# A change to a kernel

A Trainium2 kernel in raw Bass. Each change is traced through the code before it is run; then its result is given, and at the end why.

## The kernel

This version passes the check below. Parts that the changes do not touch are left out, as marked.

~~~python
import numpy as np
import concourse.bass as bass
from concourse import mybir
from contextlib import ExitStack
F32 = mybir.dt.float32
F16 = mybir.dt.float16
U32 = mybir.dt.uint32
ALU = mybir.AluOpType
ACT = mybir.ActivationFunctionType
AX_X = mybir.AxisListType.X
B, S, D = 16, 112, 256
M = 375
KC = 125
NJ = M // KC
H, HD = 16, 16
C2 = D // 128
PAIRS = H // 2
GT, GI = 4, 4
# ... lines 19 to 31 stand in the diff
QG = 4
NG = B // QG
PE_ORDER = "R R V C C V R C V C R V C R S C R C W C W R C R C T A A C C M O A A"
DVE_ORDER = "max q max q max q max max max normalise max max split copy residual"
# ... lines 36 to 43 left out
def wait_from(eng, sem, value):
    if not isinstance(value, int) or value > 0:
        eng.wait_ge(sem, value)
class Chain:
    def __init__(self, eng, sem):
        self.eng, self.sem, self.base, self.i, self.per, self.k = eng, sem, 0, None, 0, 0
# ... lines 50 to 55 left out
    def link(self, ins):
        ins.then_inc(self.sem, 1)
        self.k += 1
        if self.i is None:
            self.base += 1
            self.k = 0
            self.eng.wait_ge(self.sem, self.base)
        else:
            self.eng.wait_ge(self.sem, self.i * self.per + (self.base + self.k))
class Tally:
    def __init__(self, eng, name):
# ... lines 67 to 76 stand in the diff
            return ctx.enter_context(nc.sbuf_tensor(name, shape, dt))
        def sem(name):
            return ctx.enter_context(nc.semaphore(name))
        kscr = nc.dram_tensor("kscr", (B, C2, 128, 2, M), F16, kind="Internal").ap()
        qscr = nc.dram_tensor("qscr", (B, C2, 128, 2, S), F16, kind="Internal").ap()
        X = sb("X", [S, B * D])
# ... lines 83 to 91 left out
        ctx_sb = [sb(f"ctx{p}", [128, C2, M]) for p in (0, 1)]
# ... lines 93 to 99 left out
        ksp = [sb(f"ksp{p}", [128, C2, 2, M], F16) for p in (0, 1)]
        qsp = [sb(f"qsp{p}", [128, C2, 2, S], F16) for p in (0, 1)]
        Kp = sb("Kp", [128, NR * PAIRS * M], F16)
# ... lines 103 to 112 left out
        On = sb("On", [128, C2, S])
        xT2 = sb("xT2", [128, C2, B * S])
        wc_sb = sb("wc_sb", [128, C2, ET])
        eb_sb = sb("eb_sb", [128, ET])
# ... lines 117 to 124 stand in the diff
        used1 = sb("used1", [1, ER])
        words = sb("words", [1, 2])
        iw = sb("iw", [1, 2], U32)
        mask = sb("mask", [1, 1], U32)
# ... lines 129 to 131 left out
        NX, NH = D // 16, FI // 16
        amx, amh, rcx, rch = (sb(n, [128, k]) for n, k in (("amx", NX), ("amh", NH), ("rcx", NX), ("rch", NH)))
        scx, sch = ([sb(f"{n}{p}", [128, k]) for p in (0, 1)] for n, k in (("scx", NX), ("sch", NH)))
        spare = Pr[0][:, :, :, :].rearrange("r j h q -> r (j h q)")
# ... lines 136 to 148 stand in the diff
        qrx, qcx = (spare1[:, at + D * n:at + D * (n + 1)] for n in range(2))
        fgT, fuT = (spare[:, C2 * FI * n:C2 * FI * (n + 1)].rearrange("p (c o) -> p c o", c=C2) for n in (0, 1))
        fdT = spare[:, 2 * C2 * FI:2 * C2 * FI + 6 * D].rearrange("p (c o) -> p c o", c=6)
        xns = [spare[:, D * b:D * (b + 1)] for b in range(B)]
        xTs = [spare1[:, C2 * QG * S * g:C2 * QG * S * (g + 1)].rearrange("p (c n) -> p c n", c=C2) for g in range(NG)]
        qsps = xT2[:, :, :].rearrange("p c n -> p (c n)").bitcast(F16).rearrange(
            "p (g b c s q) -> p g b c s q", g=NG, b=QG, c=C2, s=2)
        qrw, qcw, qtw = (xT2[:, 0, 16 * NW16 * n:16 * NW16 * (n + 1)] for n in range(3))
        ps = ctx.enter_context(nc.psum_tensor("ps", [128, 8, 512], F32))
# ... lines 158 to 192 left out
        values_summed = sem("values_summed")
# ... lines 194 to 210 left out
        router_x_turned = sem("router_x_turned")
        router_xT_copied = sem("router_xT_copied")
        logits_ready = sem("logits_ready")
        logits_shifted = sem("logits_shifted")
# ... lines 215 to 222 stand in the diff
        first_gate_up_ready = sem("first_gate_up_ready")
        first_silu_ready = sem("first_silu_ready")
        first_gated = sem("first_gated")
        first_down_ready = sem("first_down_ready")
        first_added = sem("first_added")
        rest_gate_up_ready = sem("rest_gate_up_ready")
        rest_silu_ready = sem("rest_silu_ready")
        rest_gated = sem("rest_gated")
        rest_down_ready = sem("rest_down_ready")
        rest_added = sem("rest_added")
# ... lines 233 to 257 left out
        silu_table_loaded = sem("silu_table_loaded")
        block = ctx.enter_context(nc.Block())
        NW0, NW = 16 * 3, 16 * (4 + 7 + 3)
        def kslot(s):
# ... lines 262 to 267 stand in the diff
            return lambda e: word >> e & 1
        @block.sync
        def _(sp):
            for par in (0, 1):
                sp.sem_inc(split_stored[par], 16)
            def load_ctx(b, par):
                sp.dma_start(ctx_sb[par][:, :, :].rearrange("p c m -> p (c m)"),
                             ctxT[bass.ds(b, 1)].rearrange("b p n -> p (b n)")).then_inc(ctx_loaded[par], 16)
            def weight(dst, src, done):
                sp.dma_start(dst[:, :, :], src.rearrange("(c p) o -> p c o", p=128)).then_inc(done, 16)
            weight(wk[0], attn[0]["wk"], first_weights_loaded)
            load_ctx(0, 0)
            sp.dma_start(X[:, :], x).then_inc(x_loaded, 16)
            weight(wq[0], attn[0]["wq"], first_weights_loaded)
            sp.dma_start(bqk[0][:, :], attn[0]["bqk"]).then_inc(first_weights_loaded, 16)
            load_ctx(1, 1)
            for l in (0, 1):
                a = attn[l]
# ... lines 286 to 293 left out
            sp.dma_start(wc_sb[:, :, :], wc.rearrange("(c p) o -> p c o", p=128)).then_inc(weights_loaded, 16)
            sp.dma_start(eb_sb[:, :], ebias.partition_broadcast(128)).then_inc(weights_loaded, 16)
            sp.dma_start(pow_sb[:, :], powers).then_inc(weights_loaded, 16)
            for n, w in enumerate((fg, fu)):
# ... lines 298 to 300 left out
            sp.dma_start(fq[:, 12 * D:12 * D + 2 * FI].rearrange("p (t d) -> p t d", d=FI),
                         fd.rearrange("(t p) d -> p t d", p=128)).then_inc(ffn_weights_loaded, 16)
            def store_keys(b, n, par):
                for ready in (keys_high_ready, keys_low_ready):
                    sp.wait_ge(ready, n)
                sp.dma_start(kscr[bass.ds(b, 1)].rearrange("b c p s m -> p (b c) (s m)"),
                             ksp[par][:, :, :, :].rearrange("p c s m -> p c (s m)")).then_inc(split_stored[par], 16)
            def store_queries(b, n, par):
                for ready in (queries_high_ready, queries_low_ready):
                    sp.wait_ge(ready, n)
                sp.dma_start(qscr[bass.ds(b, 1)].rearrange("b c p s m -> p (b c) (s m)"),
                             qsp[par][:, :, :, :].rearrange("p c s m -> p c (s m)")).then_inc(split_stored[par], 16)
            for l in (0, 1):
                def load_values_ctx(b, par):
                    sp.dma_start(ctx_sb[par][:, :, :].rearrange("p c m -> p (c m)"), ctxT[b]).then_inc(
                        values_ctx_loaded[par], 16)
                def load_keys(b):
                    k0 = b % NR * PAIRS * M
                    for s in range(3):
                        kd = kscr[b, :, :, kslot(s)].rearrange("c (p r) m -> r (c p) m", r=32)
                        sp.dma_start(Kp[32 * s:32 * s + 32, k0:k0 + PAIRS * M].rearrange(
                            "r (p m) -> r p m", p=PAIRS), kd).then_inc(kq_loaded[b % NR], 16)
                def load_queries(b0, nb, done):
                    q0 = b0 % NR * PAIRS * 2 * S
                    for s in range(3):
                        for a in (0, 1):
                            qd = qscr[b0:b0 + nb, :, :, qslot(s)].rearrange("b c (p a r) m -> a r (b c p) m", a=2, r=HD)[a]
                            r0 = 32 * s + HD * a
                            sp.dma_start(Qz[r0:r0 + HD, q0:q0 + nb * PAIRS * 2 * S].rearrange(
                                "r (p a q) -> r p a q", p=nb * PAIRS, a=2)[:, :, a, :], qd).then_inc(done, 16)
# ... lines 331 to 344 left out
                if l == 0:
                    sp.wait_ge(keys_projected, 2)
                    load_ctx(2, 0)
                    with sp.Fori(0, B // 2 - 2) as i:
# ... lines 349 to 376 left out
                for b in range(B - 1):
# ... lines 378 to 384 left out
                            sp.wait_ge(group_stored, 16 * NG)
                        if l == 0 or b > 0:
                            load_kq(b + 3)
# ... lines 388 to 403 stand in the diff
                            load_ctx(i * 2 + (par + 3), 1 - par)
                            store_keys(i * 2 + par, i * 2 + (B + par + 2), par)
                    sp.wait_ge(keys_projected, 2 * B - 1)
# ... lines 407 to 412 left out
                    for b in range(NR):
                        load_keys(b)
                    sp.wait_ge(keys_projected, 2 * B)
# ... lines 416 to 421 stand in the diff
            with sp.Fori(0, B) as i:
                sp.wait_ge(ffn_added, i + 1)
                sp.dma_start(out[bass.ds(i, 1)].rearrange("b q d -> q (b d)"), X[:, bass.ds(i * D, D)]).then_inc(out_stored, 16)
            sp.wait_ge(out_stored, 16 * B)
        @block.gpsimd
        def _(pool):
# ... lines 428 to 445 left out
            def add_bias(l):
                pool.wait_ge(group_normalised if l else x_normalised, B)
                with pool.Fori(0, B) as i:
                    xb = X[:, bass.ds(i * D, D)]
                    nc.gpsimd.tensor_tensor(xb, xb, bo_sb[l][0:S, :], ALU.add).then_inc(bias_added, 1)
            pool.wait_ge(weights_loaded, NW)
            add_bias(0)
            def quantise_weights(b):
# ... lines 454 to 460 left out
                P.tensor_tensor(blocks(qrw), blocks(w0), spread(rcw[b % 2]), ALU.mult).then_inc(pool_link, 1)
                pool.wait_ge(pool_link, 7 * b + 1)
                P.tensor_tensor(qcw, qrw, qrw, ALU.mult).then_inc(pool_link, 1)
                pool.wait_ge(pool_link, 7 * b + 2)
                P.tensor_scalar(qtw, qcw, 4.0, 1.0, ALU.is_ge, ALU.add)
                P.tensor_scalar(qcw, qcw, 16.0, 1.0, ALU.is_ge, ALU.add).then_inc(pool_link, 1)
                pool.wait_ge(pool_link, 7 * b + 3)
                P.tensor_tensor(qcw, qcw, qtw, ALU.mult).then_inc(pool_link, 1)
                pool.wait_ge(pool_link, 7 * b + 4)
                P.tensor_scalar(qrw, qrw, PRED, None, ALU.mult)
                P.tensor_scalar(qcw, qcw, MAGIC, None, ALU.mult).then_inc(pool_link, 1)
                pool.wait_ge(pool_link, 7 * b + 5)
                P.tensor_tensor(qrw, qrw, qcw, ALU.add).then_inc(pool_link, 1)
# ... lines 474 to 476 left out
                P.tensor_tensor(blocks(w0), blocks(qrw), spread(scw[b % 2]), ALU.mult).then_inc(weights_quantised, 1)
            for b in range(B):
                quantise_weights(b)
            with pool.Fori(0, B // 2) as i:
# ... lines 481 to 486 left out
            def over(dst, src, factor, nb, done):
                blk = lambda t: t[0:S, 0:16 * nb].rearrange("p (b e) -> p b e", e=16)
                G.tensor_tensor(blk(dst), blk(src), factor[0:S, :].rearrange("p (b o) -> p b o", o=1).broadcast_to(
                    [S, nb, 16]), ALU.mult).then_inc(done, 1)
# ... lines 491 to 526 left out
        def _(pe):
            mm = nc.tensor.matmul
# ... lines 529 to 541 left out
            for l in (0, 1):
# ... lines 543 to 623 left out
                def sum_values(g, t):
# ... lines 625 to 634 left out
                    if t == GT - 1:
                        last.then_inc(values_summed, 1)
# ... lines 637 to 679 left out
                for b in range(-1, B):
# ... lines 681 to 686 left out
                    for step in ((PE_FRONT if l else PE_FIRST) if b < 0 else PE_ORDER).split():
# ... lines 688 to 702 left out
                        elif step == "M" and b < B - 1:
# ... lines 704 to 706 left out
                        elif step == "A":
# ... lines 708 to 719 left out
                if l == 0:
# ... lines 721 to 734 left out
                    def logits(b, par):
                        pe.wait_ge(router_xT_copied, b + 1)
                        for c in range(C2):
                            last = mm(psf[0:S, bass.ds(b * LGW + LG0, ET)], xT[par][:, c, :], wc_sb[:, c, :],
# ... lines 739 to 741 left out
                    with pe.Fori(0, B // 2 - 1) as i:
# ... lines 743 to 748 left out
                    with pe.Fori(0, 3) as i:
# ... lines 750 to 753 left out
                    mm(ps[0:1, 2, 0:ER], onecol[0:S, :], used[0:S, :], start=True, stop=True).then_inc(used_by_chunks, 1)
                    with pe.Fori(0, 2) as i:
                        for par in (0, 1):
                            project_keys(1, i * 2 + (B + par + 8), par, i * 16 + (after + 4 * 16))
                    in_rest = load_mask(pe)
                    with pe.Fori(0, 2) as i:
                        for par in (0, 1):
# ... lines 761 to 813 stand in the diff
                    pe.wait_ge(weights_copied, k - 1)
                for a, c, col in pieces:
                    if w < 2:
                        src, r, n = fq[0:FCH[a], (6 * w + a) * D + 128 * c:(6 * w + a) * D + 128 * c + 128], 128, FCH[a]
                    else:
                        at = 12 * D + a * FI + 128 * c
                        src, r, n = fq[:, at:at + FCH[c]], FCH[c], 128
# ... lines 821 to 828 left out
            def gate_or_up(w, bank, done):
                for half_ in (0, 1):
                    for c in range(C2):
                        last = mm(ps[0:S, bank + half_, 0:FI // 2], xqT[:, c, :],
                                  w[:, c, half_ * (FI // 2):(half_ + 1) * (FI // 2)],
                                  start=(c == 0), stop=(c == C2 - 1))
                last.then_inc(done, 1)
# ... lines 836 to 841 left out
            def ffn_down(i):
                pe.wait_ge(hqT_copied, i * 3 + 3)
                wait_from(pe, ffn_added, i)
                for c in range(6):
                    last = mm(ps[0:S, 7, 0:D], hT[0:FCH[c], c, :], fdT[0:FCH[c], c, :], start=(c == 0), stop=(c == 5))
# ... lines 847 to 866 left out
            with pe.Fori(0, B - 3) as i:
# ... lines 868 to 873 left out
        def _(act):
            A = nc.scalar.activation
# ... lines 876 to 886 left out
            for l in (0, 1):
# ... lines 888 to 892 left out
                def x_turned(g, par):
                    act.wait_ge(x_is_turned, g + 2)
                    A(xT[par][:, :, :].rearrange("p c q -> p (c q)"), ps[:, 6 + par, 0:C2 * S], ACT.Identity).then_inc(xT_copied, 1)
# ... lines 896 to 917 left out
                else:
                    for q in range(NG):
                        act.wait_ge(group_turned, q + 1)
                        t = 4 if q else 0
                        A(xTs[q], ps[:, t:t + 2, 0:QG * S], ACT.Copy).then_inc(group_xT_copied, 1)
# ... lines 923 to 928 left out
                def exps(g, k):
                    t, j = divmod(k, NJ)
                    act.wait_ge(col_scores_ready, g * NJ * GT + k + 1)
                    A(Pr[g % 2][0:KC, j, GI * t:GI * t + GI, :].rearrange("r h q -> r (h q)"),
                      ps[0:KC, 4 + k % 2, 0:GI * S], ACT.Exp, scale=scale).then_inc(exps_ready, 1)
                def values_out(g):
                    act.wait_ge(values_projected, 2 * g + 1)
                    A(Vx[g % 2][0:KC, 0:2, :, 0:HD],
                      ps[0:KC, 7, :].rearrange("r (j h d) -> r j h d", j=2, d=HD), ACT.Copy).then_inc(values_copied, 1)
                def last_values_out(g):
                    act.wait_ge(values_projected, 2 * g + 2)
                    A(Vx[g % 2][0:KC, 2, :, 0:HD], ps[0:KC, 7, 0:D].rearrange("r (h d) -> r h d", d=HD),
                      ACT.Copy).then_inc(values_copied, 1)
                def values_turned(g):
                    act.wait_ge(values_are_turned, g + 1)
                    for c in range(C2):
                        last = A(On[:, c, :], ps[:, 7, D + S * c:D + S * (c + 1)], ACT.Identity, bias=bv_sb[l][:, c:c + 1])
                    last.then_inc(values_biased, 1)
                def sums_out(g):
                    act.wait_ge(values_summed, g + 1)
                    A(Ot[:, :, :].rearrange("r t q -> r (t q)"), ps[:, 6, 0:GT * S], ACT.Copy).then_inc(sums_copied, 1)
# ... lines 950 to 965 left out
                if l == 0:
# ... lines 967 to 969 left out
                    with act.Fori(0, B // 2) as i:
                        for par in (0, 1):
# ... lines 972 to 974 left out
                            A(xT[par][:, :, :].rearrange("p c q -> p (c q)"), ps[:, par, 0:C2 * S], ACT.Copy).then_inc(router_xT_copied, 1)
                            for c in range(C2):
                                last = A(xT2[:, c, bass.ds((i * 2 + par) * S, S)], ps[:, par, c * S:(c + 1) * S], ACT.Copy)
                            last.then_inc(experts_xT_copied, 1)
                    act.wait_ge(logits_shifted, 1)
                    A(probs, probs, ACT.Exp).then_inc(router_exps_ready, 1)
                    with act.Fori(0, 5) as i:
# ... lines 982 to 984 left out
                    with act.Fori(0, 2) as i:
                        for par in (0, 1):
                            keys_high(1, i * 2 + (B + par + 12), i + 6, par)
                    rest_n = Tally(act, "act_rest")
                    A(warm[:, :], warm[:, :], ACT.Silu).then_inc(silu_table_loaded, 1)
                    act.wait_ge(silu_table_loaded, 1)
# ... lines 991 to 1007 stand in the diff
                if w < 2:
                    n = sum(FCH[a] for a, _, _ in pieces)
                    A((fgT, fuT)[w][:, c, 128 * a:128 * a + n], ps[:, k % 2, 0:n], ACT.Copy).then_inc(weights_copied, 1)
                else:
                    n, r = len(pieces) // 2, FCH[c]
                    A(fdT[0:r, c:c + n, :], ps[0:r, k % 2, 0:256 * n].rearrange("r (c o) -> r c o", o=D),
                      ACT.Copy).then_inc(weights_copied, 1)
            def xq_turned(i):
                act.wait_ge(xq_is_turned, i + 1)
                A(xqT[:, :, :].rearrange("p c q -> p (c q)"), ps[:, 4, 0:C2 * S], ACT.Copy).then_inc(xqT_copied, 1)
            def gate(i):
                act.wait_ge(ffn_gate_ready, i + 1)
                A(sg[0:S, :].rearrange("p (a b) -> p a b", a=2), ps[0:S, 0:2, 0:FI // 2], ACT.Silu).then_inc(ffn_silu_ready, 1)
            def h_turned(i):
                act.wait_ge(hq_is_turned, i + 1)
                A(hT[:, 0:3, :].rearrange("p c q -> p (c q)"), ps[:, 5, 0:3 * S], ACT.Copy).then_inc(hqT_copied, 1)
                A(hT[:, 3:5, :].rearrange("p c q -> p (c q)"), ps[:, 6, 0:2 * S], ACT.Copy).then_inc(hqT_copied, 1)
                A(hT[0:64, 5, :], ps[0:64, 6, 2 * S:3 * S], ACT.Copy).then_inc(hqT_copied, 1)
            xq_turned(0)
            gate(0)
            xq_turned(1)
            gate(1)
            xq_turned(2)
            with act.Fori(0, B - 3) as i:
                gate(i + 2)
                h_turned(i)
                xq_turned(i + 3)
            gate(B - 1)
# ... lines 1036 to 1038 left out
        def _(dve):
# ... lines 1040 to 1043 left out
            def norms(have_stats, b0=0, b1=B):
                if not have_stats:
                    for b in range(b0, b1):
                        last = V.bn_stats(stats[0:S, 6 * b:6 * b + 6], X[:, b * D:(b + 1) * D])
                    ch.link(last)
                for b in range(b0, b1):
                    last = V.bn_aggr(mv[0:S, 2 * b:2 * b + 2], stats[0:S, 6 * b:6 * b + 6])
                ch.link(last)
                mva = mv[0:S, 2 * b0:2 * b1].rearrange("p (b e) -> p b e", e=2)
                v, h, r = (a[0:S, b0:b1] for a in (var, nt, rstd))
                ch.link(V.tensor_scalar(v, mva[:, :, 1], EPS, None, ALU.add))
                ch.link(V.tensor_scalar(h.bitcast(U32), v.bitcast(U32), 1, None, ALU.logical_shift_right))
                ch.link(V.tensor_scalar(r.bitcast(U32), h.bitcast(U32), -1.0, float(0x5F3759DF), ALU.mult, ALU.add))
                for _ in range(3):
                    ch.link(V.scalar_tensor_tensor(h, r, -0.5, r, ALU.mult, ALU.mult))
                    ch.link(V.tensor_tensor(h, h, v, ALU.mult))
                    ch.link(V.scalar_tensor_tensor(r, h, 1.5, r, ALU.add, ALU.mult))
            def layer_norm(b, dst):
                return V.tensor_scalar(dst[0:S, :], X[:, bass.ds(b * D, D)], mv[0:S, bass.ds(b * 2, 1)],
                                       rstd[0:S, bass.ds(b, 1)], ALU.subtract, ALU.mult)
# ... lines 1064 to 1084 left out
            for l in (0, 1):
# ... lines 1086 to 1130 left out
                def split_maxima(g):
                    dve.wait_ge(row_maximum_taken, (g + 1) * PAIRS)
                    ch.link(V.tensor_scalar(mm16[0:S, 0:H], ext[0:S, :], -1.0, None, ALU.mult))
                    V.scalar_tensor_tensor(mm16[0:S, H:2 * H], ext[0:S, :], -1.0, mm16[0:S, 0:H],
                                           ALU.mult, ALU.subtract).then_inc(maxima_split, 1)
# ... lines 1136 to 1140 left out
                def normalise(g):
# ... lines 1142 to 1144 left out
                    V.tensor_tensor(Oq[0:S, :].rearrange("q (h d) -> q h d", d=HD), sums[:, :, 0:HD],
                                    den[0:S, :].rearrange("q (h o) -> q h o", o=1).broadcast_to([S, H, HD]),
                                    ALU.mult).then_inc(values_normalised, 1)
                def residual(g, b):
                    dve.wait_ge(bias_added, g + 1)
                    dve.wait_ge(out_projected, g + 1)
                    xb = X[:, b * D:(b + 1) * D]
                    V.tensor_tensor(xb, xb, ps[0:S, 7, 0:D], ALU.add).then_inc(residual_added, 1)
                    dve.wait_ge(residual_added, g + 1)
                    V.bn_stats(stats[0:S, b * 6:b * 6 + 6], xb).then_inc(stats_ready, 1)
# ... lines 1155 to 1195 left out
                if l == 0:
                    norms(True)
                    with dve.Fori(0, B // 2) as i:
# ... lines 1199 to 1202 left out
                    spread = lambda t: t.rearrange("q (b o) -> q b o", o=1).broadcast_to([S, B, ET])
                    lg = psf[0:S, LG0:LG0 + B * LGW].rearrange("q (b e) -> q b e", e=LGW)[:, :, 0:ET]
                    ch.link(V.tensor_reduce(top[0:S, :], lg, AX_X, ALU.max))
                    V.tensor_tensor(probs, lg, spread(top[0:S, :]), ALU.subtract).then_inc(logits_shifted, 1)
                    dve.wait_ge(router_exps_ready, 1)
                    ch.link(V.tensor_reduce(rsum[0:S, :], probs, AX_X, ALU.add))
                    ch.link(V.reciprocal(rsum[0:S, :], rsum[0:S, :]))
                    ch.link(V.tensor_tensor(probs, probs, spread(rsum[0:S, :]), ALU.mult))
                    ch.link(V.tensor_tensor(biased, probs, eb_sb[0:S, :].rearrange("q (o e) -> q o e", o=1).broadcast_to(
                        [S, B, ET]), ALU.add))
                    for b in range(B):
                        last = V.max(r8[0:S, 8 * b:8 * b + 8], biased[:, b, :])
                    ch.link(last)
                    least = r8[0:S, :].rearrange("q (b k) -> q b k", k=8)[:, :, TOPK - 1:TOPK].broadcast_to([S, B, ET])
                    ch.link(V.tensor_tensor(gt, biased, least, ALU.is_gt))
                    V.tensor_reduce(above[0:S, :], gt, AX_X, ALU.add)
                    ch.link(V.tensor_tensor(eq, biased, least, ALU.is_equal))
                    src, step = eq, 1
                    while step < ET:
                        dst = (cu, c2)[(step.bit_length() - 1) % 2]
                        V.tensor_copy(dst[:, :, 0:step], src[:, :, 0:step])
                        ch.link(V.tensor_tensor(dst[:, :, step:ET], src[:, :, step:ET], src[:, :, 0:ET - step], ALU.add))
                        src, step = dst, 2 * step
                    dst = c2 if src is cu else cu
                    ch.link(V.tensor_tensor(dst, src, spread(above[0:S, :]), ALU.add))
                    ch.link(V.scalar_tensor_tensor(eq, dst, float(TOPK), eq, ALU.is_le, ALU.mult))
                    ch.link(V.tensor_tensor(gt, gt, eq, ALU.add))
# ... lines 1230 to 1236 stand in the diff
                    ch.link(V.tensor_scalar(used1[:, :], ps[0:1, 2, 0:ER], 0.0, None, ALU.is_gt))
                    u3 = used1[:, :].rearrange("o (k i) -> o k i", i=ER // 2)
                    ch.link(V.tensor_tensor(u3, u3, pow_sb[:, :].rearrange("o (k i) -> o k i", k=1).broadcast_to(
                        [1, 2, ER // 2]), ALU.mult))
                    ch.link(V.tensor_reduce(words[:, :], u3, AX_X, ALU.add))
                    ch.link(V.tensor_copy(iw[:, :], words[:, :]))
                    ch.link(V.tensor_scalar(iw[:, 1:2], iw[:, 1:2], ER // 2, None, ALU.logical_shift_left))
# ... lines 1244 to 1275 stand in the diff
                    V.scalar_tensor_tensor(zb[0:S, :], zw[0:S, :], -1.0, mv[0:S, :].rearrange(
                        "p (b e) -> p b e", e=2)[:, :, 0], ALU.mult, ALU.mult)
                    ch.link(V.tensor_scalar(zw[0:S, :], zw[0:S, :], 1.0, None, ALU.add))
                    for b in range(B):
                        xb = X[:, b * D:(b + 1) * D]
                        last = V.tensor_scalar(xb, xb, zw[0:S, b:b + 1], zb[0:S, b:b + 1], ALU.mult, ALU.add)
# ... lines 1282 to 1299 stand in the diff
            def scales(p, src, am, sc, rc, nb):
                ch.link(V.tensor_reduce(am[0:p, :], src[0:p, 0:16 * nb].rearrange("p (b e) -> p b e", e=16),
                                        AX_X, ALU.max, apply_absolute_value=True))
                ch.link(V.tensor_scalar(sc[0:p, :], am[0:p, :], 1.0 / 6.0, 1e-12, ALU.mult, ALU.max))
                return V.reciprocal(rc[0:p, :], sc[0:p, :])
            def to_fp4(p, r, c, n):
                for k in range(3):
                    ch.link(fp4_step(p, r, c, n, k))
                return fp4_step(p, r, c, n, 3)
            def x_scales(i, par):
                ch.link(layer_norm(i, xn[0]))
# ... lines 1311 to 1314 left out
            def gate_h(i, par):
                dve.wait_ge(ffn_silu_ready, i + 1)
                dve.wait_ge(ffn_up_ready, i + 1)
                V.tensor_tensor(hf[0:S, :].rearrange("p (a b) -> p a b", a=2),
                                sg[0:S, :].rearrange("p (a b) -> p a b", a=2), ps[0:S, 2:4, 0:FI // 2],
                                ALU.mult).then_inc(h_gated, 1)
# ... lines 1321 to 1333 left out
            def ffn_sum(i):
                dve.wait_ge(ffn_down_ready, i + 1)
                xb = X[:, bass.ds(i * D, D)]
                V.tensor_tensor(xb, xb, ps[0:S, 7, 0:D], ALU.add).then_inc(ffn_added, 1)
# ... lines 1338 to 1345 left out
            with dve.Fori(0, (B - 4) // 2) as i:
# ... lines 1347 to 1354 left out
def kernel(**inputs):
# ... lines 1356 to 1359 left out
    def give(name, a):
        a = np.ascontiguousarray(a)
        arrays[name] = a
# ... lines 1363 to 1368 stand in the diff
        p = f"L{l}_xattn_"
        bias = np.stack([g[p + "bq"][:128], g[p + "bq"][128:], g[p + "bk"][:128], g[p + "bk"][128:]], axis=1)
        attn.append({"wq": give(f"wq_{l}", g[p + "Wq"].T), "wk": give(f"wk_{l}", g[p + "Wk"].T),
                     "wv": give(f"wv_{l}", g[p + "Wv"].T), "wo": give(f"wo_{l}", g[p + "W" + wo].T),
                     "bqk": give(f"bqk_{l}", bias), "bv": give(f"bv_{l}", g[p + "bv"].reshape(C2, 128).T),
                     "bo": give(f"bo_{l}", g[p + "b" + wo])})
# ... lines 1375 to 1382 stand in the diff
    r = run_bass_kernel_spmd(nc, [arrays], core_ids=[0])
    return r.results[0]["out"]
~~~

## The check

Each version is built for the chip and then run in the instruction-level simulator with its race detector on. The run must end, and the outputs must be finite and agree with the reference within bounds. A version can fail by a data race, a semaphore race, a deadlock, NaN or inf, wrong values, a read of memory that it has not written, or a refusal by the build. The simulator fills memory that was never written with NaN and refuses most reads of bytes that still belong to an earlier tile.

## Change 1, to the kernel above

~~~diff
--- before.py
+++ after.py
@@ -19,13 +19,15 @@
 ER, EZ, TOPK, EI = 32, 8, 6, 128
 ET = ER + EZ
 ESCALE = 2.5
-CH = 8
-CB = B // CH
-CT = CB * S
+CT = 2 * S
+TURN = 5
+TURNS_OF = (B - 1) // TURN
+PARTS = ((0, 3), (3, 2))
 FI = 704
 FCH = [128] * 5 + [64]
 NR = 4
-NE = 4
+NE, NO, NP = 13, 4, 2
+EW = 2 * C2 * EI + D
 PE_FIRST = "R R V V R V V R W R W R R R M"
 PE_FRONT = "turn project turn project turn R R project R R turn R R project R R M V V V V W W"
 DVE_FRONT = "low norm norm norm low max max max max low max max max max split low copy"
@@ -67,10 +69,10 @@
         self.eng, self.reg = eng, eng.alloc_register(name)
         eng.reg_mov(self.reg, 0)
     def now(self):
-        return self.eng.snap(self.reg, min_val=0, max_val=ER * CH)
+        return self.eng.snap(self.reg, min_val=0, max_val=2 * TURNS_OF * ER + 2)
     def step(self, n=1):
         self.eng.reg_add(self.reg, self.reg, n)
-def build(nc, x, ctxT, attn, wc, ebias, powers, wgu, wdn, fg, fu, fd, out):
+def build(nc, x, ctxT, attn, wc, ebias, powers, wexp, fg, fu, fd, out):
     ctx = ExitStack()
     with ctx:
         def sb(name, shape, dt=F32):
@@ -117,8 +119,7 @@
         W = sb("W", [128, B * ET])
         r8 = sb("r8", [128, B * 8])
         top, rsum, above, zw, zb = (sb(n, [128, B]) for n in ("top", "rsum", "above", "zw", "zb"))
-        wgu_sb = [sb(f"wgu{p}", [128, C2, 2 * EI]) for p in range(NE)]
-        wdn_sb = [sb(f"wdn{p}", [128, D]) for p in range(NE)]
+        own_expert = [sb(f"expert{p}", [128, EW]) for p in range(NO)]
         pow_sb = sb("pow_sb", [1, ER // 2])
         onecol = sb("onecol", [128, 1])
         used = sb("used", [128, ER])
@@ -136,13 +137,17 @@
         probs, biased, gt, eq, cu, c2 = (spare[0:S, B * ET * n:B * ET * (n + 1)].rearrange("q (b e) -> q b e", e=ET)
                                          for n in range(6))
         spare1 = Pr[1][:, :, :, :].rearrange("r j h q -> r (j h q)")
-        hfirst, hrest = ([spare1[:, CT * (2 * n + p):CT * (2 * n + p + 1)] for p in (0, 1)] for n in (0, 1))
+        hfirst = [spare1[:, S * p:S * (p + 1)] for p in (0, 1)]
+        hrest = [spare1[:, 2 * S:5 * S], spare1[:, 5 * S:7 * S]]
         sg, hf, qh = (spare1[:, FI * n:FI * (n + 1)] for n in range(3))
         xq = spare1[:, 3 * FI:3 * FI + D]
         xqT = spare1[:, 3 * FI + D:3 * FI + D + C2 * S].rearrange("p (c q) -> p c q", c=C2)
         hT = spare1[:, 3 * FI + D + C2 * S:3 * FI + D + (C2 + 6) * S].rearrange("p (c q) -> p c q", c=6)
-        kfull = [spare1[:, CH * CT + C2 * M * n:CH * CT + C2 * M * (n + 1)].rearrange("p (c m) -> p c m", c=C2)
+        kfull = [spare1[:, 8 * CT + C2 * M * n:8 * CT + C2 * M * (n + 1)].rearrange("p (c m) -> p c m", c=C2)
                  for n in (0, 1)]
+        at = 8 * CT + 2 * C2 * M
+        expert_sb = [t[:, :] for t in own_expert] + [spare1[:, at + EW * n:at + EW * (n + 1)] for n in range(NP)]
+        expert_sb += [spare[:, EW * n:EW * (n + 1)] for n in range(NE - NO - NP)]
         at = 3 * FI + D + (C2 + 6) * S
         qrh, qch = (spare1[:, at + FI * n:at + FI * (n + 1)] for n in range(2))
         at += 2 * FI
@@ -215,8 +220,7 @@
         tokens_routed = sem("tokens_routed")
         experts_xT_copied = sem("experts_xT_copied")
         router_exps_ready = sem("router_exps_ready")
-        gate_up_weights_loaded = [sem(f"gate_up_weights_loaded{p}") for p in range(NE)]
-        down_weights_loaded = [sem(f"down_weights_loaded{p}") for p in range(NE)]
+        expert_loaded = [sem(f"expert_loaded{p}") for p in range(NE)]
         used_by_token = sem("used_by_token")
         used_by_chunks = sem("used_by_chunks")
         mask_ready = sem("mask_ready")
@@ -262,6 +266,14 @@
             return (0, 0, 1)[s]
         def qslot(s):
             return (0, 1, 0)[s]
+        def first_at(e):
+            return ps[:, e % 2, 0:S], ps[:, e % 2, S:2 * S]
+        def first_sum(e):
+            return ps[0:S, 2 + e % 2, 0:D]
+        def rest_at(k):
+            return (ps[:, 4, 0:3 * S], ps[:, 5, 0:3 * S]) if k == 0 else (ps[:, 0, 0:2 * S], ps[:, 0, 2 * S:4 * S])
+        def rest_sum(k, v):
+            return ps[0:S, 2 if k else 6 + v // 2, v % 2 * D:(v % 2 + 1) * D]
         def load_mask(eng):
             eng.wait_ge(mask_ready, 1)
             word = eng.value_load(mask[0:1, 0:1])
@@ -388,16 +400,17 @@
                     flatten(b + 1)
                 if l == 0:
                     def load_expert(e):
-                        sp.dma_start(wgu_sb[e % NE][:, :, :], wgu[e].rearrange("(c p) o -> p c o", p=128)).then_inc(
-                            gate_up_weights_loaded[e % NE], 16)
-                        sp.dma_start(wdn_sb[e % NE][:, :], wdn[e]).then_inc(down_weights_loaded[e % NE], 16)
-                    for e in range(NE):
+                        sp.dma_start(expert_sb[e % NE], wexp[e]).then_inc(expert_loaded[e % NE], 16)
+                    for e in range(NO):
                         load_expert(e)
                     sp.wait_ge(values_projected, 2 * B)
                     for par in (0, 1):
                         load_ctx(par, par)
                     sp.wait_ge(keys_projected, B + 2)
                     load_ctx(2, 0)
+                    sp.wait_ge(values_summed, B)
+                    for e in range(NO, NO + NP):
+                        load_expert(e)
                     with sp.Fori(0, B // 2 - 2) as i:
                         for par in (0, 1):
                             sp.wait_ge(keys_projected, i * 2 + (B + par + 3))
@@ -416,6 +429,9 @@
                     for b in (0, 1):
                         sp.dma_start(ctx_sb[b][:, :, :].rearrange("p c m -> p (c m)"), ctxT[b]).then_inc(
                             values_ctx_loaded[b], 16)
+                    sp.wait_ge(tokens_routed, 1)
+                    for e in range(NO + NP, NE):
+                        load_expert(e)
                     for e in range(NE, ER):
                         sp.wait_ge(first_gate_up_ready, e - NE + 3)
                         load_expert(e)
@@ -761,53 +777,49 @@
                             project_keys(1, i * 2 + (B + par + 12), par, i * 16 + (after + 6 * 16))
                     pe.sem_inc(rest_added, 2)
                     rest_n = Tally(pe, "pe_rest")
-                    def gate_up(e, c, bank, done):
-                        for half_ in (0, 1):
+                    def gate_up(e, tokens, gate_at, up_at, done):
+                        for half_, out in ((0, gate_at), (1, up_at)):
                             for q in range(C2):
-                                last = mm(ps[:, bank, half_ * CT:(half_ + 1) * CT],
-                                          wgu_sb[e % NE][:, q, EI * half_:EI * half_ + EI],
-                                          xT2[:, q, c * CT:(c + 1) * CT], start=(q == 0), stop=(q == C2 - 1))
+                                last = mm(out, expert_sb[e % NE][:, EI * (2 * q + half_):EI * (2 * q + half_ + 1)],
+                                          xT2[:, q, tokens], start=(q == 0), stop=(q == C2 - 1))
                         last.then_inc(done, 1)
-                    def down(e, h, bank, done):
-                        for v in range(CB):
-                            last = mm(ps[0:S, bank, v * D:(v + 1) * D], h[:, v * S:(v + 1) * S], wdn_sb[e % NE][:, :],
-                                      start=True, stop=True)
+                    def down(e, h, outs, done):
+                        for v, out in enumerate(outs):
+                            last = mm(out, h[:, v * S:(v + 1) * S], expert_sb[e % NE][:, 2 * C2 * EI:], start=True, stop=True)
                         last.then_inc(done, 1)
                     def first_gate_up(e):
                         if e < ER:
-                            pe.wait_ge(gate_up_weights_loaded[e % NE], 16 * (e // NE + 1))
+                            pe.wait_ge(expert_loaded[e % NE], 16 * (e // NE + 1))
                             if e >= 2:
                                 pe.wait_ge(first_gated, e - 1)
-                            gate_up(e, 0, e % 2, first_gate_up_ready)
+                            gate_up(e, slice(0, S), *first_at(e), first_gate_up_ready)
                     def first_down(e):
-                        pe.wait_ge(down_weights_loaded[e % NE], 16 * (e // NE + 1))
                         pe.wait_ge(first_gated, e + 1)
                         if e >= 2:
                             pe.wait_ge(first_added, e - 1)
-                        down(e, hfirst[e % 2], 4 + e % 2, first_down_ready)
-                    def rest_gate_up(e, c):
-                        gate_up(e, c, 2 + c % 2, rest_gate_up_ready)
-                    def rest_down(e, c):
+                        if e % 2 == 0 and e > 0:
+                            pe.wait_ge(rest_added, rest_n.now() + 2)
+                        down(e, hfirst[e % 2], [first_sum(e)], first_down_ready)
+                    def rest_down(e, k):
                         rest_n.step()
                         n = rest_n.now()
                         pe.wait_ge(rest_gated, n)
                         pe.wait_ge(rest_added, n)
-                        down(e, hrest[c % 2], 6 + c % 2, rest_down_ready)
+                        down(e, hrest[k], [rest_sum(k, v) for v in range(PARTS[k][1])], rest_down_ready)
                     first_gate_up(0)
                     pe.wait_ge(keys_high_ready, 2 * B + 1)
                     for e in range(ER):
+                        first_gate_up(e + 1)
+                        first_down(e)
                         with pe.If(in_rest(e)):
-                            for c in range(1, CH):
-                                rest_gate_up(e, c)
-                                if c == 1:
-                                    first_down(e)
-                                else:
-                                    rest_down(e, c - 1)
-                            first_gate_up(e + 1)
-                            rest_down(e, CH - 1)
-                        with pe.Else():
-                            first_gate_up(e + 1)
-                            first_down(e)
+                            with pe.Fori(0, TURNS_OF) as i:
+                                for k, (b0, nb) in enumerate(PARTS):
+                                    if k == 1:
+                                        pe.wait_ge(first_gated, min(e + 2, ER))
+                                    gate_up(e, bass.ds(i * (TURN * S) + (b0 + 1) * S, nb * S), *rest_at(k), rest_gate_up_ready)
+                                rest_down(e, 0)
+                                pe.wait_ge(first_added, e + 1)
+                                rest_down(e, 1)
             pe.wait_ge(weights_quantised, B)
             for k, (w, pieces) in enumerate(TURNS):
                 if k >= 2:
@@ -991,17 +1003,18 @@
                     def first_silu(e):
                         if e < ER:
                             act.wait_ge(first_gate_up_ready, e + 1)
-                            A(hfirst[e % 2], ps[:, e % 2, 0:CT], ACT.Silu).then_inc(first_silu_ready, 1)
-                    def rest_silu(c):
+                            A(hfirst[e % 2], first_at(e)[0], ACT.Silu).then_inc(first_silu_ready, 1)
+                    def rest_silu(k):
                         rest_n.step()
                         act.wait_ge(rest_gate_up_ready, rest_n.now())
-                        A(hrest[c % 2], ps[:, 2 + c % 2, 0:CT], ACT.Silu).then_inc(rest_silu_ready, 1)
+                        A(hrest[k], rest_at(k)[0], ACT.Silu).then_inc(rest_silu_ready, 1)
                     first_silu(0)
                     for e in range(ER):
+                        first_silu(e + 1)
                         with act.If(in_rest(e)):
-                            for c in range(1, CH):
-                                rest_silu(c)
-                        first_silu(e + 1)
+                            for i in range(TURNS_OF):
+                                for k in range(2):
+                                    rest_silu(k)
             for k, (w, pieces) in enumerate(TURNS):
                 act.wait_ge(weights_turned, k + 1)
                 a, c, _ = pieces[0]
@@ -1230,7 +1243,7 @@
                     w3 = W[0:S, :].rearrange("q (b e) -> q b e", e=ET)
                     V.scalar_tensor_tensor(w3, probs, ESCALE, gt, ALU.mult, ALU.mult).then_inc(tokens_routed, 1)
                     dve.wait_ge(tokens_routed, 1)
-                    ch.link(V.tensor_reduce(used[0:S, :], W[0:S, CB * ET:].rearrange("q (b e) -> q e b", e=ET)[:, 0:ER, :],
+                    ch.link(V.tensor_reduce(used[0:S, :], W[0:S, ET:].rearrange("q (b e) -> q e b", e=ET)[:, 0:ER, :],
                                             AX_X, ALU.max))
                     V.tensor_scalar(used[0:S, :], used[0:S, :], 0.0, None, ALU.is_gt).then_inc(used_by_token, 1)
                     dve.wait_ge(used_by_chunks, 1)
@@ -1244,32 +1257,30 @@
                     V.tensor_tensor(mask[:, :], iw[:, 0:1], iw[:, 1:2], ALU.bitwise_or).then_inc(mask_ready, 1)
                     in_rest = load_mask(dve)
                     rest_gates, rest_adds = Tally(dve, "dve_rest_gates"), Tally(dve, "dve_rest_adds")
-                    def gate(h, bank, done):
-                        V.tensor_tensor(h, h, ps[:, bank, CT:2 * CT], ALU.mult).then_inc(done, 1)
-                    def add(e, c, bank, done):
-                        for v in range(CB):
-                            b = CB * c + v
-                            xb = X[:, b * D:(b + 1) * D]
-                            last = V.scalar_tensor_tensor(xb, ps[0:S, bank, v * D:(v + 1) * D],
-                                                          W[0:S, e + b * ET:e + b * ET + 1], xb, ALU.mult, ALU.add)
-                        last.then_inc(done, 1)
+                    def gate(h, up, done):
+                        V.tensor_tensor(h, h, up, ALU.mult).then_inc(done, 1)
+                    def add(e, b, total):
+                        xb = X[:, b * D:(b + 1) * D]
+                        return V.scalar_tensor_tensor(xb, total, W[0:S, e + b * ET:e + b * ET + 1], xb, ALU.mult, ALU.add)
                     def first_gate(e):
                         if e < ER:
                             dve.wait_ge(first_silu_ready, e + 1)
-                            gate(hfirst[e % 2], e % 2, first_gated)
+                            gate(hfirst[e % 2], first_at(e)[1], first_gated)
                     def first_add(e):
                         dve.wait_ge(first_down_ready, e + 1)
                         if e >= 1:
                             dve.wait_ge(first_added, e)
-                        add(e, 0, 4 + e % 2, first_added)
-                    def rest_gate(c):
+                        add(e, 0, first_sum(e)).then_inc(first_added, 1)
+                    def rest_gate(k):
                         rest_gates.step()
                         dve.wait_ge(rest_silu_ready, rest_gates.now())
-                        gate(hrest[c % 2], 2 + c % 2, rest_gated)
-                    def rest_add(e, c):
+                        gate(hrest[k], rest_at(k)[1], rest_gated)
+                    def rest_add(e, i, k):
                         rest_adds.step()
                         dve.wait_ge(rest_down_ready, rest_adds.now())
-                        add(e, c, 6 + c % 2, rest_added)
+                        for v in range(PARTS[k][1]):
+                            last = add(e, 1 + TURN * i + PARTS[k][0] + v, rest_sum(k, v))
+                        last.then_inc(rest_added, 1)
                     w0 = W[0:S, :].rearrange("q (b e) -> q b e", e=ET)[:, :, ER:ET]
                     ch.link(V.tensor_reduce(zw[0:S, :], w0, AX_X, ALU.add))
                     ch.link(V.tensor_tensor(zw[0:S, :], zw[0:S, :], rstd[0:S, :], ALU.mult))
@@ -1282,18 +1293,14 @@
                     ch.link(last)
                     first_gate(0)
                     for e in range(ER):
+                        first_gate(e + 1)
+                        first_add(e)
                         with dve.If(in_rest(e)):
-                            for c in range(1, CH):
-                                rest_gate(c)
-                                if c == 1:
-                                    first_add(e)
-                                else:
-                                    rest_add(e, c - 1)
-                            first_gate(e + 1)
-                            rest_add(e, CH - 1)
-                        with dve.Else():
-                            first_gate(e + 1)
-                            first_add(e)
+                            for i in range(TURNS_OF):
+                                for k in range(2):
+                                    rest_gate(k)
+                                for k in range(2):
+                                    rest_add(e, i, k)
                     dve.wait_ge(first_added, ER)
                     dve.wait_ge(rest_added, rest_adds.now() + 2)
                     V.memset(junk[:, :], 0.0).then_inc(experts_done, 1)
@@ -1363,6 +1370,9 @@
         return nc.dram_tensor(name, a.shape, mybir.dt.from_np(a.dtype), kind="ExternalInput").ap()
     def by_half(a):
         return a.reshape(B, C2, 128, M).transpose(0, 2, 1, 3).reshape(B, 128, C2 * M)
+    def by_rows(a):
+        n, c, o = a.shape[0], a.shape[1] // 128, a.shape[2]
+        return a.reshape(n, c, 128, o).transpose(0, 2, 1, 3).reshape(n, 128, c * o)
     g = {k: np.asarray(v) for k, v in inputs.items()}
     attn = []
     for l, wo in ((0, "o"), (1, "p")):
@@ -1375,8 +1385,8 @@
     args = [give("x_in", g["x"].transpose(1, 0, 2).reshape(S, B * D)), give("ctxT", by_half(g["ctx_1024"].transpose(0, 2, 1))), attn,
             give("wc", g["L0_ffn_classifier_weight"].T), give("ebias", g["L0_ffn_e_score_correction_bias"]),
             give("powers", 2.0 ** np.arange(ER // 2, dtype=np.float32).reshape(1, -1)),
-            give("wgu", g["L0_ffn_gate_up_proj"][:ER].transpose(0, 2, 1)),
-            give("wdn", g["L0_ffn_down_proj"].transpose(0, 2, 1)),
+            give("wexp", np.concatenate([by_rows(g["L0_ffn_gate_up_proj"][:ER].transpose(0, 2, 1)),
+                                         by_rows(g["L0_ffn_down_proj"].transpose(0, 2, 1))], axis=2)),
             give("fg", g["L1_ffn_w_gate"]), give("fu", g["L1_ffn_w_up"]), give("fd", g["L1_ffn_w_down"])]
     out = nc.dram_tensor("out", (B, S, D), F32, kind="ExternalOutput").ap()
     build(nc, *args, out)
~~~

### Trace

1. The hunks in order.
- Constants: `TURN=5`, `TURNS_OF=3`, `PARTS=((0,3),(3,2))`, `NE=13`, `NO=4`, `NP=2`, `EW=768`; `CT` stays 224.
- `Tally.now` bound; `build` takes `wexp`.
- `own_expert` replaces `wgu_sb` and `wdn_sb`.
- `hfirst`, `hrest`, `kfull` and new `expert_sb` views in `spare1` and `spare`.
- Semaphores `expert_loaded[13]`.
- PSUM helpers: first gate/up in banks 0/1, first sums in 2/3, rest part 0 in 4/5, part 1 in 0, rest sums in 6/7 and 2.
- Sync queue: loads in three stages.
- PE, ACT and DVE expert loops reordered, batch 0 first, then three turns of five batches.
- `used` from batch 1 on; host packing by `by_rows`.

2. Views. `Pr[p]` is viewed as `r (j h q)`; with 3 column blocks, 16 heads and 112 queries that is 5376 columns. Seven slots in `spare` take 7*768 = 5376, an exact fit. In `spare1`, `kfull` spans 1792..3292, slots 4 and 5 span 3292..4828, `hfirst` 0..224, `hrest` 224..560 and 560..784. Nothing overlaps. Own tiles: 4*768*4 = 12288 bytes, equal to the old 4*(2048+1024).

3. Packing. `by_rows` of gate/up (32,256,256) puts row block c at c*256, so the column is 256q+128*half. The read `EI * (2 * q + half_)` matches. Down is (32,128,256) after the transpose, one block at column 512, and the read is `2 * C2 * EI:` = 512. The concatenation needs 32 experts in the down array, which was passed unsliced; its declared shape is not printed. The old code loaded it only for e below ER. This remains a small unknown.

4. Loads into Pr. Could slots 4 and 5 overwrite `Pr[1]` while it is read? `sp.wait_ge(values_summed, B)` precedes them; `last.then_inc(values_summed, 1)` is on the last matmul at `t == GT - 1`, and matmuls complete in program order by the Trainium skill's TensorE page, so all 16 groups have been read. The exps writes came before them through `exps_ready`.
Could this wait hang? PE would need a fourth layer-1 context before the last sums. Three contexts are loaded ahead of the wait. The printed projections that remain follow the attention loop; where the first ones sit is in omitted lines. No cycle shows.

5. Slots 6..12 wait `tokens_routed` >= 1, set by the instruction that computes `W` from `probs` and `gt`. Afterwards the printed DVE lines read `W`, `used` and `iw`, never a `spare` view. ACT's Exp into `probs` was already consumed through `router_exps_ready`. Closed. These loads follow the wait `keys_projected` 2*B, whose projections precede the expert loop on PE, so no expert is needed for it.

6. Slot reuse. Expert 13 into slot 0 waits `first_gate_up_ready` >= 3. PE issues `first_gate_up(2)` in iteration 1, after all of expert 0's down and rest matmuls. The last, e=31, waits 21, set by gate-up 20; expert 18 ended in iteration 18 and gate-up 20 is issued in iteration 19. Good. `expert_loaded[p]` goes 16, 32, 48 for slots 0..5; PE met the earlier threshold before the next load could issue, so no increment can stand in for another. The removed down-weight wait is covered because the down block lies in the same DMA awaited in `first_gate_up(e)`.

7. Bank 0. Can rest part 1 overwrite first data? `pe.wait_ge(first_gated, min(e + 2, ER))` means experts e and e+1 have been gated, including the even one in bank 0. At e=31 it is 32, which `first_gate(31)` reaches. The next first gate-up into bank 0 follows `rest_down(e, 1)`, whose `rest_gated >= n` covers part 1. ACT's read precedes that gating. Banks 4/5 are freed likewise by `rest_down(e, 0)`.

8. Bank 2. Part 1 sums wait `first_added >= e+1`, so first sums up to e have been read. An even `first_down` waits `rest_n.now() + 2`: with the initial 2, every rest add so far. For e=2 after two full experts that is 12+2 = 14; the total is 14. Repeated part 1 sums wait `rest_added >= n`, so add n-2, the previous part 1, is done. Bank 3 holds odd first sums only, guarded by `first_added >= e-1`. Banks 6/7 have the same n-2 rule. Widths: 336, 448 and 512 fp32 columns each fit a bank; `start=True` groups in one bank are finished one after another, so cleared bits cost nothing.

9. Hang check for a rest expert e. PE issues gate-up e+1 and down e; ACT does silu e+1, DVE gates e+1 and adds e; all their inputs are issued. Turn: PE part 0, then part 1 after `first_gated`; ACT silu 0, 1; DVE gates 0, 1; PE down 0 and, after `first_added`, down 1; DVE adds 0, 1. Does the even first-down wait close a ring? DVE reaches those adds in the iteration before, needing only rest downs already issued. At e=0, n=1 and 2 meet the initial 2. Without rest work only the first chain runs. No ring.

10. Tallies. PE steps twice in each of 3 loop trips, ACT and DVE six times unrolled: 192 at most over 32 experts, and 194 for the `+2` wait, within the `max_val` 194. Each `now()` takes a fresh snap after the register is stepped.

11. Indices and h tiles. Token slices start at i*560+(b0+1)*112; the last is 1120+448 = 1568, length 224, ending at 1792 = B*S. DVE batches 1+5i+b0+v run 1..15, matching both the PE slices and `W[0:S, ET:]`. `hrest[k]` is rewritten by ACT only after the next gate-up, which PE issues after the previous down. `hfirst[e%2]` for e+2 likewise follows `first_down(e)`.

12. X updates on DVE: the same batch returns six rest adds later. `rest_down_ready >= n` implies `rest_added >= n`, so add n-2 is visible, and n-6 with it. Batch 0 waits `first_added >= e`. DVE takes one PSUM input in both gate and add, as the Trainium skill's PSUM page requires.

13. Entry and exit. Who used banks 2..5 before? `first_down(0)` waits `first_gated >= 1`, behind every earlier DVE read in its FIFO, ACT's first silu, and the `keys_high_ready` wait. Bank 2's `used` counts were read before the mask. Afterwards DVE waits `first_added` 32 and all rest adds before `experts_done`, so layer 1 reuses `spare` with the expert reads complete.

14. The riskiest new access is sharing banks 0 and 2 between first and rest work; `pe.wait_ge(first_gated, min(e + 2, ER))`, `pe.wait_ge(first_added, e + 1)` and `rest_n.now() + 2` close it. What is left is omitted code: the early layer-1 projections and any other use of removed names. No fault was found, so the forecast is a pass.

Verdict before the run: it passes the check (chance of passing: 84 in 100).

### Result

The version passed the check. It also gave the right result on a Trainium2 chip.

## Why change 1 passed

A near version failed with a data race:

~~~text
PsumBankConflict: PSUM bank conflict (core 0): Activation READ(ps) and the earlier PE WRITE(ps) both use PSUM bank 0, partitions 0-31, and nothing orders them: the earlier instruction is PE instruction #1945 and engine Activation is only synchronized with PE instructions through #1941.
Prior Instruction I-3917 :  PE Matmult out=[dt.float32@ps_set+336:[[4096, 128], [1, 112]]] in=[dt.float32@xT2_set+1792:[[3584, 128], [1, 112]], dt.float32@expert1_set+384:[[768, 128], [1, 128]]] start_tensor_calc=False stop_tensor_calc=True tile_size=(128, 128) tile_position=(0, 0)  update:S[first_gate_up_ready]++1
[cut]
~~~

From that version to this one:

~~~diff
--- before.py
+++ after.py
@@ -268,12 +268,11 @@
             return (0, 1, 0)[s]
         def first_at(e):
-            at = e % 2 * 2 * S
-            return ps[:, 0, at:at + S], ps[:, 0, at + S:at + 2 * S]
+            return ps[:, e % 2, 0:S], ps[:, e % 2, S:2 * S]
         def first_sum(e):
-            return ps[0:S, 1, e % 2 * D:(e % 2 + 1) * D]
+            return ps[0:S, 2 + e % 2, 0:D]
         def rest_at(k):
-            return (ps[:, 2, 0:3 * S], ps[:, 3, 0:3 * S]) if k == 0 else (ps[:, 4, 0:2 * S], ps[:, 4, 2 * S:4 * S])
+            return (ps[:, 4, 0:3 * S], ps[:, 5, 0:3 * S]) if k == 0 else (ps[:, 0, 0:2 * S], ps[:, 0, 2 * S:4 * S])
         def rest_sum(k, v):
-            return ps[0:S, 5 + 2 * k + v // 2, v % 2 * D:(v % 2 + 1) * D]
+            return ps[0:S, 2 if k else 6 + v // 2, v % 2 * D:(v % 2 + 1) * D]
         def load_mask(eng):
             eng.wait_ge(mask_ready, 1)
@@ -799,4 +798,6 @@
                         if e >= 2:
                             pe.wait_ge(first_added, e - 1)
+                        if e % 2 == 0 and e > 0:
+                            pe.wait_ge(rest_added, rest_n.now() + 2)
                         down(e, hfirst[e % 2], [first_sum(e)], first_down_ready)
                     def rest_down(e, k):
@@ -814,7 +815,10 @@
                             with pe.Fori(0, TURNS_OF) as i:
                                 for k, (b0, nb) in enumerate(PARTS):
+                                    if k == 1:
+                                        pe.wait_ge(first_gated, min(e + 2, ER))
                                     gate_up(e, bass.ds(i * (TURN * S) + (b0 + 1) * S, nb * S), *rest_at(k), rest_gate_up_ready)
-                                for k in range(2):
-                                    rest_down(e, k)
+                                rest_down(e, 0)
+                                pe.wait_ge(first_added, e + 1)
+                                rest_down(e, 1)
             pe.wait_ge(weights_quantised, B)
             for k, (w, pieces) in enumerate(TURNS):
~~~

The place most easily broken is the overlap of two routed experts. The only wait on gating inside `first_gate_up(e + 1)` is `pe.wait_ge(first_gated, e - 1)` for its own e, so at e=0, or where expert e-1 had no rest work, expert e may still be read by ACT and DVE. The line that makes this safe is `return ps[:, e % 2, 0:S], ps[:, e % 2, S:2 * S]`: consecutive experts take different PSUM banks.

The near version put both in bank 0 at different columns. Its PE #1945 writes `ps_set+336` using `expert1` and increments `first_gate_up_ready`. That is expert 1's up half (224 + 112). ACT is ordered only through #1941, four matmuls earlier, likely the end of expert 0's group, so the read is likely `first_silu(0)`. The rule is in the message and on the Trainium skill's PSUM page: two engines on one bank and quadrant must be ordered, whatever the columns.

Bank 0 is now also used by rest part 1. `pe.wait_ge(first_gated, min(e + 2, ER))` holds that write until both experts are gated. Bank 2 is guarded by `pe.wait_ge(first_added, e + 1)` and `rest_n.now() + 2`. What dropping those waits would do was not run.

The trace in hindsight. The forecast was right. Steps 7 and 8 decided it, with the counts 14 and 32 holding on recount. One gap: no step says outright that ACT's silu of expert e and PE's gate-up of e+1 need separate banks; step 1 lists banks 0/1, and step 7 treats only the sharing with part 1. Step 2's 5376 columns and steps 4 and 13 lean on left-out lines: the declaration of `Pr`, the early layer-1 projections and earlier bank users. The pass settles the open doubts of steps 3 and 4, the shape of the down weights and a hang at `values_summed`, for the inputs that were run.

To carry over. When a change repacks PSUM for work that runs one expert ahead, check by bank, not by column, that each PE write is ordered after the other engines' reads of that bank. Where a bank is shared, count the wait that frees it.
